# A change to a kernel

A Trainium2 kernel in raw Bass. Each change is traced through the code before it is run; then its result is given, and at the end why.

## The inputs

From the reference program:

~~~python
kernel_name = 'mk_perceiver_d2_seqx_r4_3369b1'
~~~

The reference program's inputs, by name, type and shape:

~~~text
x: float32 [2, 256, 256]
ctx_768: float32 [2, 4096, 192]
L0_xattn_Wq: float32 [256, 1024]
L0_xattn_Wk: float32 [192, 1024]
L0_xattn_Wv: float32 [192, 1024]
L0_xattn_Wo: float32 [1024, 256]
L0_xattn_bo: float32 [256]
L0_xattn_q_down: float32 [256, 32]
L0_xattn_q_up: float32 [32, 1024]
L0_xattn_q_alpha: float32 [1]
L0_xattn_k_down: float32 [192, 32]
L0_xattn_k_up: float32 [32, 1024]
L0_xattn_k_alpha: float32 [1]
L0_xattn_v_down: float32 [192, 32]
L0_xattn_v_up: float32 [32, 1024]
L0_xattn_v_alpha: float32 [1]
L0_xattn_o_down: float32 [1024, 32]
L0_xattn_o_up: float32 [32, 256]
L0_xattn_o_alpha: float32 [1]
L0_xattn_Wk_ipa: float32 [192, 1024]
L0_xattn_Wv_ipa: float32 [192, 1024]
L0_attn_W_in: float32 [1288, 256]
L0_attn_b_in: float32 [1288]
L0_attn_conv_w: float32 [768, 4]
L0_attn_conv_b: float32 [768]
L0_attn_dt_bias: float32 [8]
L0_attn_A_log: float32 [8]
L0_attn_D: float32 [8]
L0_attn_norm_w: float32 [512]
L0_attn_W_out: float32 [256, 512]
L0_attn_b_out: float32 [256]
L0_ffn_gate_w: float32 [8, 256]
L0_ffn_w_gate: float32 [8, 128, 256]
L0_ffn_w_up: float32 [8, 128, 256]
L0_ffn_w_down: float32 [8, 256, 128]
L1_xattn_Wq: float32 [256, 256]
L1_xattn_bq: float32 [256]
L1_xattn_Wk: float32 [192, 256]
L1_xattn_bk: float32 [256]
L1_xattn_Wv: float32 [192, 256]
L1_xattn_bv: float32 [256]
L1_xattn_Wo: float32 [256, 256]
L1_xattn_bo: float32 [256]
L1_xattn_ln_gamma: float32 [256]
L1_xattn_ln_beta: float32 [256]
L1_attn_w_q: float32 [256, 256]
L1_attn_w_k: float32 [256, 256]
L1_attn_w_v: float32 [256, 256]
L1_attn_w_o: float32 [256, 256]
L1_ffn_gate_w: float32 [8, 256]
L1_ffn_beta: float32 [8]
L1_ffn_gate_proj_w: float32 [8, 256, 512]
L1_ffn_up_proj_w: float32 [8, 256, 512]
L1_ffn_down_proj_w: float32 [8, 512, 256]
L1_ffn_shared_gate_w: float32 [1, 256, 512]
L1_ffn_shared_up_w: float32 [1, 256, 512]
L1_ffn_shared_down_w: float32 [1, 512, 256]
~~~

## The kernel

This version passes the check below. Parts that the changes do not touch are left out, as marked.

~~~python
from contextlib import ExitStack
import numpy as np
import concourse.bass as bass
from concourse import mybir
from concourse.alu_op_type import AluOpType as ALU
F32 = mybir.dt.float32
F32R = mybir.dt.float32r
U32 = mybir.dt.uint32
ACT = mybir.ActivationFunctionType
AX = mybir.AxisListType.X
P = 128
B = 2
L = 256
D = 256
T = B * L
TT = T // P
DC = D // P
CD = 192
CB = CD - P
N = 4096
KT = N // P
# ... lines 22 to 29 left out
        self.ones = self.sbuf(ctx, "ones", [P, P])
        self.psum = ctx.enter_context(nc.psum_tensor("psum_banks", [P, 8, BANK], F32))
        self.context_parts = nc.dram_tensor("ctx_parts", (B, 3, P, N), F32, kind="Internal").ap()
    def sbuf(self, ctx, name, shape, dtype=F32, side=None):
        return ctx.enter_context(self.nc.sbuf_tensor(self.unused(name), shape, dtype, side=side or "left"))
    def sem(self, ctx, name, lasting=False):
        semaphore = (self.program if lasting else ctx).enter_context(self.nc.semaphore(self.unused(name)))
        if not lasting:
            assert semaphore.num not in self.counted, "a semaphore that hasn't been cleared since its last use"
            self.counted.add(semaphore.num)
        return semaphore
# ... lines 41 to 46 left out
            def _(pool):
                for first, last in zip(firsts, lasts):
                    pool.sem_clear(range(first, last + 1))
# ... lines 50 to 62 left out
            def _(sp):
                sp.dma_start(core.x[:, :, :],
                             core.args["x"].rearrange("b (t p) d -> p (b t) d", p=P)).then_inc(x_in, 16)
                start_large(sp)
                sp.wait_ge(x_in, 16)
            @block.scalar
            def _(act):
                start_small(act)
            @block.gpsimd
            def _(pool):
                pool.memset(core.ident[:, :], 0.0).then_inc(zeroed, 1)
                pool.memset(core.ones[:, :], 1.0)
                pool.wait_ge(zeroed, 1)
                pool.affine_select(out=core.ident[:, :], in_=core.ident[:, :], compare_op=ALU.not_equal, fill=1.0,
                                   base=0, pattern=[[-1, P]], channel_multiplier=1)
def layernorm_transposed(core, xnT, tag, meanwhile=None, rows=None):
    nc, psum = core.nc, core.psum
# ... lines 80 to 94 left out
            def _(sp):
                if meanwhile:
                    meanwhile(sp)
# ... lines 98 to 114 left out
            def _(act):
                act.wait_ge(has_moments, TT + 1)
                act.activation(std[:, :], moments[:, :, 1], ACT.Sqrt, bias=eps[:, :]).then_inc(has_std, 1)
                act.wait_ge(transposed, TT)
                act.activation(xnT[:, 0, :], psum[:, 0, :], ACT.Copy)
# ... lines 120 to 130 left out
QUADS = H0 // 4
RANK = 32
IPA = 4
SCALE0 = HD0 ** -0.5
CHUNK = 512
CHUNKS = N // CHUNK
STEPS = KT // 2
# ... lines 138 to 170 left out
    nc, psum = core.nc, core.psum
# ... lines 172 to 185 left out
            def _(sp):
                for i, w in enumerate((wk, wv)):
                    sp.wait_ge(lo_ready, 2 * i + 2)
                    sp.dma_start(w_parts[i], w[:, :, :].bitcast(F32)).then_inc(parts_stored, 16)
# ... lines 190 to 228 left out
            def _(act):
                for j, n in enumerate("kv"):
                    out = wk if n == "k" else wv
                    for c in range(2):
                        act.wait_ge(summed, 4 * j + 2 * c + 2)
                        act.activation(out[:, 2 * c, :], raw[n][:, c, :], ACT.Copy).then_inc(hi_ready, 1)
def l0_queries(core, wq, xnT, qT, last, tokens):
    nc, psum = core.nc, core.psum
# ... lines 237 to 241 left out
            def _(sp):
                for dst, src in last.pairs:
                    sp.dma_start(dst, src).then_inc(last.arrived, 16)
                for step in range(tokens.SLOTS):
                    tokens.start(sp, step)
# ... lines 247 to 256 left out
            def _(dve):
                for j in range(PAIRS):
                    dve.wait_ge(q_done, j + 1)
                    dve.tensor_copy(qT[:, j, :], psum[:, j % 4, :]).then_inc(q_kept, 1)
# ... lines 261 to 271 left out
        at = quad % QUADS * QW0
        sp.dma_start(self.wv_q[:, :, :].bitcast(F32), self.w_parts[1, :, :, at:at + QW0]).then_inc(self.wv_in, 16)
def own_half(chunk, parity):
    rows = slice(CB, P) if parity == 0 else slice(0, CB)
# ... lines 276 to 285 left out
    s.arrived = core.sem(ctx, "ipa_in")
    return s
def l0_last_weights_and_context(core, last, qT, p_ipaT, parts_stored, first_w, tokens, started, cA_hi, cA_lo, cB):
    nc, psum = core.nc, core.psum
    HK = H0 * IPA
    G, SLOTS, STEPS_C = tokens.G, tokens.SLOTS, tokens.STEPS
# ... lines 292 to 305 left out
        k_done = core.sem(ctx, "k_ipa_done")
        k_ready = core.sem(ctx, "k_ipa_ready")
        sT_done = core.sem(ctx, "sT_ipa_done")
        sT_kept = core.sem(ctx, "sT_ipa_kept")
        s_done = core.sem(ctx, "s_ipa_done")
# ... lines 311 to 330 left out
            def _(pool):
                pool.memset(k_block[:, :, :, :], 0.0).then_inc(consts, 1)
# ... lines 333 to 467 left out
class ContextLoads:
    G = 4
    SLOTS = 4
    STEPS = KT // G
    def __init__(self, core, ctx, b):
        self.core, self.b = core, b
        self.tok = core.sbuf(ctx, f"ctx_tok_b{b}", [P, self.SLOTS, self.G, 2 * P])
        self.arrived = [core.sem(ctx, f"ctx_arrived{i}_b{b}") for i in range(self.SLOTS)]
    def start(self, sp, step):
        rows = slice(step * self.G * P, (step + 1) * self.G * P)
        slot = step % self.SLOTS
# ... lines 479 to 524 left out
def l0_attention(core, keep, late, first_w, cA_hi, cA_lo, cB, qT, p_ipaT):
    nc, psum = core.nc, core.psum
    QW = 4 * HD0
# ... lines 528 to 530 left out
    SLOTS = 4
# ... lines 532 to 543 left out
        keys = core.sbuf(ctx, "keys", [P, 2, 2, N], F32R)
        values = core.sbuf(ctx, "values", [P, KT, QW])
# ... lines 546 to 552 left out
        probs = core.sbuf(ctx, "probs", [P, SLOTS, 2, 2, L])
        sums = core.sbuf(ctx, "sums", [P, 2, 2, L])
        raw = core.sbuf(ctx, "raw_out", [P, 2, L])
        sem = lambda n: core.sem(ctx, n)
# ... lines 557 to 559 left out
        k_done, v_done = sem("k_done"), sem("v_done")
        k_hi = sem("k_hi")
        k_lo = sem("k_lo")
        v_kept = sem("v_kept")
# ... lines 564 to 572 left out
        s_done = sem("scores_done")
        p_ready = sem("probs_ready")
        pv_done = sem("pv_done")
# ... lines 576 to 1097 left out
        cA_hi = core.sbuf(late, "cA_hi", [P, N], F32R, side="right")
        cA_lo = core.sbuf(late, "cA_lo", [P, N], F32R, side="right")
        cB = core.sbuf(late, "cB", [P, N], F32R, side="right")
# ... lines 1101 to 1117 left out
XT = DIN // P
CT = XT + 2
# ... lines 1120 to 1124 left out
    nc, psum = core.nc, core.psum
    with ExitStack() as ctx:
        turned = core.sem(ctx, tag + "_w_turned")
        kept = [core.sem(ctx, f"{tag}_w_kept{i}") for i in range(2)]
# ... lines 1129 to 1139 left out
            def _(act):
                for i, (src, dst) in enumerate(items):
                    if i % 2 == 0:
                        rows, cols = src.shape
                        act.wait_ge(turned, i + 1)
                        act.activation(dst, psum[0:cols, i % 8, 0:rows], ACT.Copy).then_inc(kept[0], 1)
            @block.vector
            def _(dve):
                for i, (src, dst) in enumerate(items):
                    if i % 2 == 1:
                        rows, cols = src.shape
                        dve.wait_ge(turned, i + 1)
                        dve.tensor_copy(dst, psum[0:cols, i % 8, 0:rows]).then_inc(kept[1], 1)
# ... lines 1153 to 1155 left out
    arrived = [core.sem(ctx, f"{tag}_arrived{i}", lasting=True) for i in range(2)]
# ... lines 1157 to 1162 left out
        def _(sp):
            start(sp, 0)
        @block.scalar
        def _(act):
            start(act, 1)
# ... lines 1168 to 1171 left out
        def _(sp):
            for semaphore, count in loads:
                sp.wait_ge(semaphore, count)
# ... lines 1175 to 1177 left out
    nc, psum = core.nc, core.psum
# ... lines 1179 to 1197 left out
            def _(pool):
                pool.memset(xpad[:, :, :, 0:TAPS - 1], 0.0).then_inc(padded, 1)
# ... lines 1200 to 1263 left out
    nc, psum = core.nc, core.psum
# ... lines 1265 to 1348 left out
            def _(act):
                for u in range(UNITS):
                    act.wait_ge(gap_ready, 2 * u + 2)
                    if u >= 2:
                        act.wait_ge(mix_ready, u - 1)
                    act.activation(decay[:, u % 2, :], gap[:, u % 2, :], ACT.Exp).then_inc(decay_ready, 1)
# ... lines 1355 to 1381 left out
    nc, psum = core.nc, core.psum
    with ExitStack() as ctx:
        sq = core.sbuf(ctx, "y_squared", [P, XT, T])
# ... lines 1385 to 1388 left out
        squared = core.sem(ctx, "y_squared_ready")
# ... lines 1390 to 1397 left out
            def _(pool):
                pool.memset(eps[:, :], SSM_EPS).then_inc(biased, 1)
                for c in range(1, XT, 2):
                    pool.tensor_tensor(s.y[:, c, :], s.y[:, c, :], s.z[:, c, :], ALU.mult).then_inc(gated, 1)
                pool.tensor_tensor(core.x[:, :, :], core.x[:, :, :], s.b_out[:, None, :].to_broadcast([P, TT, D]),
                                   ALU.add).then_inc(biased, 1)
# ... lines 1404 to 1458 left out
    s.arrived = core.sem(ctx, "ssm_arrived", lasting=True)
# ... lines 1460 to 1501 left out
    s.bias = core.sbuf(ctx, tag + "_beta", [P, EX])
    s.arrived = core.sem(ctx, tag + "_gate_in")
# ... lines 1504 to 1510 left out
def route(core, xnT, w, beta, top, weight, tag, sort=None):
    nc, psum = core.nc, core.psum
    with ExitStack() as ctx:
        gate, bias, gate_in, loads = w.gate, w.bias, w.arrived, w.loads
# ... lines 1515 to 1519 left out
        index = core.sbuf(ctx, tag + "_index", [P, TT, 8], U32)
# ... lines 1521 to 1536 left out
            def _(pool):
                pool.iota(number[:, :], pattern=[[1, EX]], base=0, channel_multiplier=0,
                          allow_small_or_imprecise_dtypes=True).then_inc(numbered, 1)
                if sort is not None:
                    sort_constants(pool, sort, numbered)
# ... lines 1542 to 1555 left out
            def _(act):
                act.wait_ge(logit_ready, 1)
                act.activation(e[:, :, :], logit[:, :, :], ACT.Exp, scale=-1.0).then_inc(exp_ready, 1)
# ... lines 1559 to 1616 left out
    s.arrived = core.sem(ctx, "l1w_first_arrived", lasting=True)
# ... lines 1618 to 1625 left out
    nc, psum, a = core.nc, core.psum, core.args
# ... lines 1627 to 1655 left out
                def _(sp):
                    for dst, src in w_l1.pairs:
                        sp.dma_start(dst, src).then_inc(w_l1.arrived, 16)
# ... lines 1659 to 1696 left out
                def _(act):
                    for e in range(EX):
                        act.wait_ge(gate_done, e + 1)
                        if e >= 2:
                            act.wait_ge(hidden_ready, e - 1)
                        act.activation(act_gate[:, e % 2, :], psum[:, 2, :], ACT.Silu).then_inc(silu_ready, 1)
# ... lines 1703 to 1726 left out
MT = M1 // P
# ... lines 1728 to 1731 left out
RAW_SLOTS = 3
# ... lines 1733 to 1744 left out
    s.arrived = [core.sem(ctx, f"moe1_w_arrived{i}", lasting=True) for i in range(RAW_SLOTS)]
# ... lines 1746 to 1759 left out
    s.before = core.sbuf(ctx, "tokens_before", [P, P])
# ... lines 1761 to 1768 left out
    s.slot = core.sbuf(ctx, "choice_slot", [P, CHOICES], U32)
# ... lines 1770 to 1784 left out
def l1_mixture(core, s):
    nc, psum, a = core.nc, core.psum, core.args
    with ExitStack() as ctx:
# ... lines 1788 to 1793 left out
        w_gu, wd, arrived = s.w_gu, s.wd, s.arrived
# ... lines 1795 to 1809 left out
        sem = lambda n: core.sem(ctx, "moe1_" + n)
# ... lines 1811 to 1823 left out
        routed, _ = routed_weights(core)
# ... lines 1825 to 1840 left out
        with nc.Block() as block:
# ... lines 1842 to 2090 left out
            def _(pool):
                def split_down(lot):
                    slot, raw = lot % 2, lot % RAW_SLOTS
# ... lines 2094 to 2110 left out
H1, HD1 = 16, 16
GROUP = 4
GROUPS = H1 // GROUP
GD = GROUP * HD1
VW = HD1 + 1
HEAD_PAIRS = H1 // 2
SCALE1 = HD1 ** -0.5
NORM_EPS = 1e-12
def l1x_queries(core, s, first):
    nc, psum = core.nc, core.psum
    with ExitStack() as ctx:
# ... lines 2122 to 2124 left out
        sq = core.sbuf(ctx, "q1_squared", [P, TT, D])
        ss = core.sbuf(ctx, "q1_sum_squares", [P, TT])
        norm = core.sbuf(ctx, "q1_norm", [P, TT])
# ... lines 2128 to 2132 left out
        squared = core.sem(ctx, "q1_ss_ready")
# ... lines 2134 to 2141 left out
            def _(sp):
                for c in range(C_SLOTS):
                    load_context_parts(sp, core, 0, s.c, c)
                sp.wait_ge(s.arrived, 16 * len(s.pairs))
# ... lines 2146 to 2160 left out
            def _(pool):
                pool.memset(qn[:, :, :, 3, :], 0.0).then_inc(padded, 1)
# ... lines 2163 to 2197 left out
def l1x_weights(core, s, first):
    nc = core.nc
    with ExitStack() as ctx:
        raw = first.raw
        hi = core.sem(ctx, "wkv1_hi")
        with nc.Block() as block:
            @block.sync
            def _(sp):
                with nc.allow_non_contiguous_dma(reason="vectors of a few hundred elements as columns"):
                    for dst, src in s.pairs:
                        sp.dma_start(dst, src).then_inc(s.arrived, 16)
            @block.scalar
            def _(act):
                act.wait_ge(first.arrived, 16 * len(first.pairs))
                for c in range(2):
                    act.activation(s.wkv[:, 2 * c, :], raw[:, c, :, :].rearrange("p k n -> p (k n)"),
                                   ACT.Copy).then_inc(hi, 1)
            @block.vector
            def _(dve):
                for c in range(2):
                    dve.wait_ge(hi, c + 1)
                    dve.tensor_tensor(s.wkv[:, 2 * c + 1, :], raw[:, c, :, :].rearrange("p k n -> p (k n)"),
                                      s.wkv[:, 2 * c, :].bitcast(F32), ALU.subtract)
C_SLOTS = 3
C_PARTS_AT = 210912
def context_part_buffers(core, ctx):
    c = Tiles()
    c.parts = core.nc.alloc_sbuf_tensor_at(core.unused("c1_parts"), [P, 3, C_SLOTS, CHUNK], F32R, offset=C_PARTS_AT)
    c.arrived = [[core.sem(ctx, f"c1_arrived{i}_b{b}") for i in range(C_SLOTS)] for b in range(B)]
    return c
def load_context_parts(sp, core, b, c, n):
# ... lines 2229 to 2240 stand in the diff
        sem = lambda n: core.sem(ctx, n)
        k_done = sem("k1_done")
        k_hi = sem("k1_hi")
        k_lo = sem("k1_lo")
        squared = sem("k1_squared_ready")
        v_done = sem("v1_done")
        v_kept = sem("v1_kept")
        n_done = sem("k1_norms_done")
        n_read = sem("k1_norms_read")
        n_step = sem("k1_norm_step")
        pairs_padded = sem("k_pairs_padded")
        sq_summed = sem("k1_squares_summed")
# ... lines 2253 to 2284 stand in the diff
                                             start=n == 0, stop=n == len(passes) - 1)
                        last.then_inc(k_done, 1)
                def project_values(c, slot):
                    for half in range(2):
                        pe.wait_ge(v_kept, c * 2 + half + 1)
                        for j in range(2):
                            g = 2 * half + j
                            for n, (part, operand) in enumerate(passes):
                                last = pe.matmul(psum[:, 4 + half, j * D:(j + 1) * D], operand[:, slot, g * P:(g + 1) * P],
                                                 s.wkv[:, part, D:2 * D], start=n == 0, stop=n == len(passes) - 1)
                        last.then_inc(v_done, 1)
                def sum_squares(c):
                    pe.wait_ge(sq_summed, c + 1)
                    pe.wait_ge(n_read, c + 1)
# ... lines 2299 to 2301 left out
                    last.then_inc(n_done, 1)
                pe.sem_inc(n_done, 1)
                for c in range(CHUNKS):
                    project_keys(c, c % SLOTS)
                    if c >= 1:
                        sum_squares(c - 1)
                    project_values(c, c % SLOTS)
                sum_squares(CHUNKS - 1)
            @block.scalar
# ... lines 2311 to 2324 stand in the diff
                        keys_hi(c, d)
                    for d in range(2):
                        squares(c, d)
                act.wait_ge(n_read, CHUNKS + 2)
# ... lines 2329 to 2354 stand in the diff
                for c in range(CHUNKS):
                    for d in range(2):
# ... lines 2357 to 2382 stand in the diff
        sem = lambda n: core.sem(ctx, n)
        s_done = sem("scores1_done")
        p_ready = sem("probs1_ready")
        pv_done = sem("pv1_done")
        kept = sem("o1_kept")
# ... lines 2388 to 2405 stand in the diff
                    kt = step % KT
                    act.wait_ge(s_done, step + 1)
                    if step >= PROB_SLOTS:
                        act.wait_ge(pv_done, step - PROB_SLOTS + 1)
                    bank = 2 + 2 * (step % 3)
                    act.activation(probs[:, step % PROB_SLOTS, :, :], psum[:, bank:bank + 2, :].rearrange("p t (a q) -> p (t a) q", q=L),
                                   ACT.Exp, scale=inv_norm[:, kt:kt + 1]).then_inc(p_ready, 1)
# ... lines 2413 to 2442 stand in the diff
                    if step + 2 < STEPS1:
                        scores(step + 2)
                    weigh(step)
def l1x_output(core, s, w_self, w_mixture):
    nc, psum = core.nc, core.psum
    with ExitStack() as ctx:
        inv = core.sbuf(ctx, "o1_inv", [P, TT, H1])
        o = core.sbuf(ctx, "o1", [P, TT, D])
# ... lines 2451 to 2457 left out
        sem = lambda n: core.sem(ctx, n)
# ... lines 2459 to 2461 left out
        with nc.Block() as block:
            @block.sync
            def _(sp):
                for dst, src in w_self.pairs:
                    sp.dma_start(dst, src).then_inc(w_self.arrived, 16)
                _, shared = routed_weights(core)
                fetch_expert(w_mixture, sp, 0, shared, 0)
                clear_slots(w_mixture, sp)
            @block.gpsimd
            def _(pool):
                pool.memset(w_mixture.zeros[:, :], 0.0).then_inc(w_mixture.zeros_ready, 1)
                pool.memset(eps[:, :], LN_EPS).then_inc(qp_biased, 1)
                pool.tensor_tensor(s.Qp[:, :, :], s.Qp[:, :, :], s.bo[:, None, :].to_broadcast([P, TT, D]),
                                   ALU.add).then_inc(qp_biased, 1)
# ... lines 2476 to 2529 left out
            def _(act):
                act.wait_ge(chain, 3 * TT)
                act.wait_ge(qp_biased, 1)
                act.activation(std[:, :], moments[:, :, 1], ACT.Sqrt, bias=eps[:, :]).then_inc(std_ready, 1)
def l1_cross_attention(core, ctx, first):
    s = Tiles()
    s.Qp = core.sbuf(ctx, "Qp", [P, TT, D])
    s.q_parts = core.sbuf(ctx, "q1_parts_turned", [P, HEAD_PAIRS, T], F32R)
    s.wkv = core.sbuf(ctx, "wkv1", [P, SPLITS, 2 * D], F32R)
    s.bk = core.sbuf(ctx, "bk1", [P, DC])
    s.bv = core.sbuf(ctx, "bv1", [P, D])
# ... lines 2541 to 2543 left out
    s.wo = core.sbuf(ctx, "wo1", [P, DC, D])
    s.o_raw = core.sbuf(ctx, "o_raw1", [P, GROUPS, T])
    a = core.args
    s.arrived = core.sem(ctx, "l1w_arrived", lasting=True)
    s.pairs = [(s.bk[:, :], columns(a["L1_xattn_bk"])),
               (s.bv[:, :], broadcast_rows(a["L1_xattn_bv"], P)),
               (s.bo[:, :], broadcast_rows(a["L1_xattn_bo"], P)),
               (s.gamma[:, :], broadcast_rows(a["L1_xattn_ln_gamma"], P)),
# ... lines 2552 to 2570 stand in the diff
def l1_self_attention_weights(core, ctx):
    a, s = core.args, Tiles()
    s.cos = core.sbuf(ctx, "rope_cos_t", [P, 2, HD1])
    s.sin = core.sbuf(ctx, "rope_sin_t", [P, 2, HD1])
    s.raw = core.sbuf(ctx, "self_raw", [P, 4, DC, D])
    s.arrived = core.sem(ctx, "self_w_arrived", lasting=True)
    s.pairs = [(s.raw[:, i, :, :], a[f"L1_attn_w_{n}"].rearrange("(c p) n -> p c n", p=P)) for i, n in enumerate("qkvo")]
    s.pairs += [(s.cos[:, :, :], a["rope_cos"].rearrange("(t p) d -> p t d", p=P)),
                (s.sin[:, :, :], a["rope_sin"].rearrange("(t p) d -> p t d", p=P))]
    s.loads = [(s.arrived, 16 * len(s.pairs))]
    return s
def l1_self_attention(core, s):
    nc, psum = core.nc, core.psum
    with ExitStack() as ctx:
# ... lines 2585 to 2599 left out
        with ExitStack() as mid:
# ... lines 2601 to 2603 left out
            parts = core.sbuf(mid, "qk_self_parts", [P, TT, 2, H1, 4, HD1])
            sem = lambda n: core.sem(mid, n)
            qk_done, v_done, rotated, summed, v_kept = (sem(n) for n in ("qk_done", "vself_done", "qk_rotated_step", "qk_summed", "v_self_kept"))
            hi_ready, hi_spread, lo_ready, padded = (sem(n) for n in ("qk_self_hi_ready", "qk_self_hi_spread", "qk_self_lo_ready", "qk_self_padded"))
            turned, kept = sem("qk_self_turned"), [sem("qk_self_kept_act"), sem("qk_self_kept_dve")]
# ... lines 2609 to 2614 left out
            with nc.Block() as block:
# ... lines 2616 to 2675 left out
                def _(dve):
# ... lines 2677 to 2688 left out
                    def split(t):
                        whole = qk[:, t, :].rearrange("p (h d) -> p h d", d=HD1)
# ... lines 2691 to 2706 left out
        QT = L // P
# ... lines 2708 to 2711 left out
        probs = core.sbuf(ctx, "self_probs", [P, 4, GROUP, L])
        neg_max = core.sbuf(ctx, "self_neg_max", [P, TT, HEAD_PAIRS, 2])
        neg_turned = core.sbuf(ctx, "self_neg_max_turned", [H1, T], F32R)
        o_raw = core.sbuf(ctx, "self_o_raw", [P, GROUPS, T])
# ... lines 2716 to 2718 left out
        sem = lambda n: core.sem(ctx, n)
        s_done, max_ready, neg_ready, p_ready, pv_done, kept, inv_ready, o_ready, back, o_turned, oT_ready, y_done = (
# ... lines 2721 to 2724 left out
        SLOTS = 3
        def bank_of(i):
            return 2 + 2 * (i % SLOTS)
        with nc.Block() as block:
# ... lines 2729 to 2737 left out
            def _(pe):
                def scores(i):
                    item, bank = items[i], bank_of(i)
                    if i >= SLOTS:
                        other = items[i - SLOTS]
# ... lines 2743 to 2749 left out
                    else:
                        kind, b, x, y = item
                        g, at = (y, x) if kind == "top" else (x, y)
                        if kind == "exp":
                            pe.wait_ge(neg_in[b], 16 * HEAD_PAIRS)
                        tile, whole = slice(b * L + at * P, b * L + (at + 1) * P), slice(b * L, (b + 1) * L)
# ... lines 2756 to 2847 left out
        stored = core.sem(ctx, "stored")
        with nc.Block() as block:
            @block.sync
            def _(sp):
                sp.dma_start(out.rearrange("b (t p) d -> p (b t) d", p=P), core.x[:, :, :]).then_inc(stored, 16)
                sp.wait_ge(stored, 16)
def perceiver(nc, args, out):
    with ExitStack() as ctx:
        core = Core(nc, ctx, args)
# ... lines 2857 to 2882 left out
    for name, value in {**inputs, "rope_cos": cos, "rope_sin": sin}.items():
        value = np.ascontiguousarray(value)
# ... lines 2885 to 2890 left out
~~~

## The check

Each version is built for the chip and then run in the instruction-level simulator with its race detector on. The run must end, and the outputs must be finite and agree with the reference within bounds. A version can fail by a data race, a semaphore race, a deadlock, NaN or inf, wrong values, a read of memory that it has not written, or a refusal by the build. The simulator fills memory that was never written with NaN and refuses most reads of bytes that still belong to an earlier tile.

## Change 1, to the kernel above

~~~diff
--- before.py
+++ after.py
@@ -2229,12 +2229,25 @@
     for i in range(3):
         sp.dma_start(c.parts[:, i, n % C_SLOTS, :].bitcast(F32),
                      core.context_parts[b, i, :, n * CHUNK:(n + 1) * CHUNK]).then_inc(c.arrived[b][n % C_SLOTS], 16)
-def l1x_keys_values(core, b, s, keys, values, inv_norm, k_ready):
+K_SLOTS = 2
+def keep_values_half(dve, core, s, b, c, half, bank, v_done, v_kept):
+    dve.wait_ge(v_done, c * 2 + half + 1)
+    for j in range(2):
+        last = dve.tensor_tensor(
+            s.values[b][:, :, bass.ds(c * 4 + 2 * half + j, 1), :, 0:HD1].rearrange("p g a h d -> p (g a) h d"),
+            core.psum[:, bank, j * D:(j + 1) * D].rearrange("p (g h d) -> p g h d", h=GROUP, d=HD1),
+            s.bv[:, :].rearrange("p (g h d) -> p g h d", h=GROUP, d=HD1), ALU.add)
+    last.then_inc(v_kept, 1)
+def store_keys(sp, s, b, c, stored):
+    sp.dma_start(s.k_parts[b, :, :, :, c * CHUNK:(c + 1) * CHUNK].rearrange("a d p n -> p a d n"),
+                 s.k_staged[:, c % K_SLOTS, :, :, :].bitcast(F32)).then_inc(stored[c % K_SLOTS], 16)
+def l1x_keys_values(core, s, inv_norm, k_ready, stored):
     nc, psum = core.nc, core.psum
     G = 4
     SLOTS = C_SLOTS
+    staged = s.k_staged
     cA_hi, cA_lo, cB = (s.c.parts[:, i, :, :] for i in range(3))
-    arrived = s.c.arrived[b]
+    arrived = s.c.arrived[0]
     with ExitStack() as ctx:
         sq = core.sbuf(ctx, "k1_squared", [P, 2, CHUNK])
         norm = core.sbuf(ctx, "k1_norm", [P, KT])
@@ -2253,32 +2266,34 @@
         with nc.Block() as block:
             @block.gpsimd
             def _(pool):
-                pool.memset(values[:, :, :, :, HD1], 1.0)
-                pool.memset(s.values_flat[:, GROUPS * KT * GROUP * VW:], 0.0)
-                if b == 0:
-                    for half in range(2):
-                        pool.memset(s.k_pairs[:, half, :, :].bitcast(F32), 0.0).then_inc(pairs_padded, 1)
+                for b in range(B):
+                    pool.memset(s.values[b][:, :, :, :, HD1], 1.0)
+                    pool.memset(s.values_flat[b][:, GROUPS * KT * GROUP * VW:], 0.0)
+                for half in range(2):
+                    pool.memset(s.k_pairs[:, half, :, :].bitcast(F32), 0.0).then_inc(pairs_padded, 1)
                 for c in range(CHUNKS):
                     pool.wait_ge(squared, c * 2 + 4)
                     pool.tensor_tensor(sq[:, 0, :], sq[:, 0, :], sq[:, 1, :], ALU.add).then_inc(sq_summed, 1)
             @block.sync
             def _(sp):
-                for c in range(SLOTS, CHUNKS):
-                    sp.wait_ge(v_done, 2 * (c - SLOTS + 1))
-                    load_context_parts(sp, core, b, s.c, c)
-                    if c == CHUNKS // 2 + 2:
-                        if b == 0:
-                            sp.wait_ge(pairs_padded, 2)
-                        sp.wait_ge(k_hi, CHUNKS * 2)
-                        sp.wait_ge(k_lo, CHUNKS * 2 + 4)
-                        load_key_pairs(sp, s, keys, 0, 0, k_ready)
+                for c in range(CHUNKS):
+                    sp.wait_ge(k_lo, 2 * c + 4)
+                    store_keys(sp, s, 0, c, stored)
+                    if c + SLOTS < CHUNKS:
+                        sp.wait_ge(v_done, 2 * (c + 1))
+                        load_context_parts(sp, core, 0, s.c, c + SLOTS)
+                    if c == CHUNKS // 2:
+                        sp.wait_ge(pairs_padded, 2)
+                        for slot in range(K_SLOTS):
+                            sp.wait_ge(stored[slot], CHUNKS // 2 // K_SLOTS * 16)
+                        load_key_pairs(sp, s, 0, 0, 0, k_ready)
             @block.tensor
             def _(pe):
                 passes = ((0, cA_hi), (1, cA_hi), (0, cA_lo), (2, cB), (3, cB))
                 def project_keys(c, slot):
                     pe.wait_ge(arrived[slot], (c // SLOTS + 1) * 48)
                     for d in range(2):
-                        pe.wait_ge(k_lo, c * 4 + 2 * d + 2)
+                        pe.wait_ge(k_lo, c * 2 + d + 1)
                         pe.wait_ge(squared, c * 2 + d + 1)
                         for n, (part, operand) in enumerate(passes):
                             last = pe.matmul(psum[:, 2 + d, :], s.wkv[:, part, d * P:(d + 1) * P], operand[:, slot, :],
@@ -2311,14 +2326,14 @@
             def _(act):
                 act.sem_inc(squared, 2)
                 def keys_hi(c, d):
+                    if c >= K_SLOTS:
+                        act.wait_ge(stored[c % K_SLOTS], c // K_SLOTS * 16)
                     act.wait_ge(k_done, c * 2 + d + 1)
-                    for half in range(2):
-                        rows = slice(GD * half, GD * (half + 1))
-                        act.activation(keys[rows, 2 * d + half, bass.ds(c * CHUNK, CHUNK)], psum[rows, 2 + d, :],
-                                       ACT.Identity, bias=s.bk[rows, d:d + 1]).then_inc(k_hi, 1)
+                    act.activation(staged[:, c % K_SLOTS, 0, d, :], psum[:, 2 + d, :], ACT.Identity,
+                                   bias=s.bk[:, d:d + 1]).then_inc(k_hi, 1)
                 def squares(c, d):
                     act.wait_ge(n_done, c + 1)
-                    act.wait_ge(k_lo, c * 4 + 2 * d + 6)
+                    act.wait_ge(k_lo, c * 2 + d + 3)
                     act.activation(sq[:, d, :], psum[:, 2 + d, :], ACT.Square, bias=s.bk[:, d:d + 1]).then_inc(squared, 1)
                 for c in range(CHUNKS):
                     for d in range(2):
@@ -2329,26 +2344,14 @@
                 act.activation(norm[:, :], inv_norm[:, :], ACT.Sqrt).then_inc(n_step, 1)
             @block.vector
             def _(dve):
-                dve.sem_inc(k_lo, 4)
+                dve.sem_inc(k_lo, 2)
                 dve.sem_inc(v_kept, 2)
                 dve.sem_inc(n_read, 2)
                 def keys_lo(c, d):
-                    for half in range(2):
-                        rows, other = slice(GD * half, GD * (half + 1)), slice(GD * (1 - half), GD * (2 - half))
-                        dve.wait_ge(k_hi, c * 4 + 2 * d + half + 1)
-                        cols = bass.ds(c * CHUNK, CHUNK)
-                        dve.scalar_tensor_tensor(keys[other, 2 * d + half, cols], psum[rows, 2 + d, :],
-                                                 s.bk[rows, d:d + 1], keys[rows, 2 * d + half, cols].bitcast(F32),
-                                                 ALU.add, ALU.subtract).then_inc(k_lo, 1)
-                def keep_values(c):
-                    for half in range(2):
-                        dve.wait_ge(v_done, c * 2 + half + 1)
-                        for j in range(2):
-                            last = dve.tensor_tensor(
-                                values[:, :, bass.ds(c * G + 2 * half + j, 1), :, 0:HD1].rearrange("p g a h d -> p (g a) h d"),
-                                psum[:, 4 + half, j * D:(j + 1) * D].rearrange("p (g h d) -> p g h d", h=GROUP, d=HD1),
-                                s.bv[:, :].rearrange("p (g h d) -> p g h d", h=GROUP, d=HD1), ALU.add)
-                        last.then_inc(v_kept, 1)
+                    dve.wait_ge(k_hi, c * 2 + d + 1)
+                    dve.scalar_tensor_tensor(staged[:, c % K_SLOTS, 1, d, :], psum[:, 2 + d, :], s.bk[:, d:d + 1],
+                                             staged[:, c % K_SLOTS, 0, d, :].bitcast(F32), ALU.add,
+                                             ALU.subtract).then_inc(k_lo, 1)
                 def keep_norms(c):
                     dve.wait_ge(n_done, c + 2)
                     dve.tensor_copy(inv_norm[:, bass.ds(c * G, G)], psum[:, 6 + c % 2, 0:G]).then_inc(n_read, 1)
@@ -2357,26 +2360,241 @@
                         keys_lo(c, d)
                     if c >= 1:
                         keep_norms(c - 1)
-                    keep_values(c)
+                    for half in range(2):
+                        keep_values_half(dve, core, s, 0, c, half, 4 + half, v_done, v_kept)
                 keep_norms(CHUNKS - 1)
                 dve.wait_ge(n_step, 1)
                 dve.tensor_scalar(norm[:, :], norm[:, :], NORM_EPS, None, ALU.max).then_inc(n_step, 1)
                 dve.wait_ge(n_step, 2)
                 dve.reciprocal(inv_norm[:, :], norm[:, :])
 HT = KT // 2
-PAIR_COPIES = 3 * GROUP
-def load_key_pairs(sp, s, keys, g, half, k_ready):
+PAIR_COPIES = 2 * 3
+HALVES = 2 * GROUPS
+STEPS1 = GROUPS * KT
+def load_key_pairs(sp, s, b, g, half, k_ready):
     cols = slice(half * HT * P, (half + 1) * HT * P)
+    for r in range(2):
+        for i, part in enumerate((0, 1, 0)):
+            to = GD * r + HD1 * i
+            rows = s.k_parts[b, part, g // 2, GD * (g % 2):GD * (g % 2 + 1), cols]
+            sp.dma_start(s.k_pairs[to:to + HD1, half, :, :].bitcast(F32),
+                         rows.rearrange("(t r w) n -> r w t n", r=2, w=HD1)[r, :, :, :]).then_inc(k_ready[half], 16)
+def score_products(pe, core, s, b, step, bank):
+    g, kt = step // KT, step % KT
+    half, at = kt // HT, kt % HT * P
+    for pair in range(2):
+        for h in range(2):
+            rows = slice(GD * h, GD * (h + 1))
+            last = pe.matmul(core.psum[:, bank + h, pair * L:(pair + 1) * L], s.k_pairs[rows, half, pair, at:at + P],
+                             s.q_parts[rows, 2 * g + pair, b * L:(b + 1) * L], start=True, stop=True)
+    return last
+def weigh_products(pe, core, s, b, step, probs):
+    g, kt = step // KT, step % KT
     for r in range(GROUP):
-        hi, lo = GD * (g % 2) + HD1 * r, GD * (1 - g % 2) + HD1 * r
-        for i, row in enumerate((hi, lo, hi)):
-            to = GD * (r % 2) + HD1 * i
-            sp.dma_start(s.k_pairs[to:to + HD1, half, r // 2, :].bitcast(F32),
-                         keys[row:row + HD1, g, cols].bitcast(F32)).then_inc(k_ready[half], 16)
-def l1x_attention(core, b, s, keys, inv_norm, k_ready):
+        at = ((g * KT + kt) * GROUP + r) * VW
+        last = pe.matmul(core.psum[32 * r:32 * r + 32, g % 2, 0:L], s.values_flat[b][:, at:at + 32],
+                         probs[:, r % 2 * 2 + r // 2, :], start=kt == 0, stop=kt == KT - 1, tile_position=(0, 32 * r))
+    return last
+KV_FROM, KV_TO = 6, 123
+KEY_PASSES = 5
+KV_TILES = ("key0", "value0", "norm", "key1", "value1")
+PIECES_OF_TILE = {"key0": 5, "key1": 5, "norm": 4, "value0": 10, "value1": 10}
+PIECE_COST = {"key0": 18, "key1": 18, "norm": 18, "value0": 10, "value1": 10}
+def next_row_pieces():
+    pieces = []
+    for c in range(CHUNKS + 1):
+        for kind in KV_TILES:
+            if (kind == "norm" and c >= 1) or (kind != "norm" and c < CHUNKS):
+                pieces += [(kind, c - (kind == "norm"), n) for n in range(PIECES_OF_TILE[kind])]
+    whole = sum(PIECE_COST[kind] for kind, c, n in pieces)
+    of_step = {step: [] for step in range(STEPS1)}
+    spent = 0
+    for piece in pieces:
+        of_step[KV_FROM + spent * (KV_TO - KV_FROM) // whole].append(piece)
+        spent += PIECE_COST[piece[0]]
+    return of_step
+def kv_bank(kind, c):
+    return 6 + (5 * (c + (kind == "norm")) + KV_TILES.index(kind)) % 2
+def l1x_attention_and_next_keys(core, s, inv_norm, k_ready, stored):
     nc, psum = core.nc, core.psum
-    HALVES = 2 * GROUPS
-    STEPS1 = GROUPS * KT
+    G = 4
+    SLOTS = C_SLOTS
+    staged = s.k_staged
+    cA_hi, cA_lo, cB = (s.c.parts[:, i, :, :] for i in range(3))
+    arrived = s.c.arrived[1]
+    pieces = next_row_pieces()
+    last_step = {(kind, c): step for step in pieces for kind, c, n in pieces[step]}
+    with ExitStack() as ctx:
+        PROB_SLOTS = 3
+        probs = core.sbuf(ctx, "probs1", [P, PROB_SLOTS, GROUP, L])
+        sq = core.sbuf(ctx, "k1_squared", [P, 2, 2, CHUNK])
+        norm = core.sbuf(ctx, "k1_norm", [P, KT])
+        sem = lambda n: core.sem(ctx, n)
+        s_done = sem("scores1_done")
+        p_ready = sem("probs1_ready")
+        pv_done = sem("pv1_done")
+        kept = sem("o1_kept")
+        k_done = sem("next_k1_done")
+        k_hi = sem("next_k1_hi")
+        k_lo = sem("next_k1_lo")
+        squared = sem("next_k1_squared_ready")
+        sq_summed = sem("next_k1_squares_summed")
+        v_done = sem("next_v1_done")
+        v_kept = sem("next_v1_kept")
+        n_done = sem("next_k1_norms_done")
+        n_read = sem("next_k1_norms_read")
+        n_step = sem("next_k1_norm_step")
+        with nc.Block() as block:
+            @block.sync
+            def _(sp):
+                for c in range(SLOTS):
+                    load_context_parts(sp, core, 1, s.c, c)
+                for slot in range(K_SLOTS):
+                    sp.wait_ge(stored[0][slot], CHUNKS // K_SLOTS * 16)
+                load_key_pairs(sp, s, 0, 0, 1, k_ready[0])
+                for n in range(HALVES):
+                    sp.wait_ge(k_lo, 2 * n + 2)
+                    store_keys(sp, s, 1, n, stored[1])
+                    if n + SLOTS < CHUNKS:
+                        sp.wait_ge(v_done, 2 * n + 2)
+                        load_context_parts(sp, core, 1, s.c, n + SLOTS)
+                    sp.wait_ge(pv_done, (n + 1) * HT)
+                    if n + 2 < HALVES:
+                        load_key_pairs(sp, s, 0, (n + 2) // 2, n % 2, k_ready[0])
+                    else:
+                        for slot in range(K_SLOTS):
+                            sp.wait_ge(stored[1][slot], CHUNKS // 2 // K_SLOTS * (n % 2 + 1) * 16)
+                        load_key_pairs(sp, s, 1, 0, n % 2, k_ready[1])
+            @block.gpsimd
+            def _(pool):
+                for c in range(CHUNKS):
+                    pool.wait_ge(squared, c * 2 + 2)
+                    pool.tensor_tensor(sq[:, c % 2, 0, :], sq[:, c % 2, 0, :], sq[:, c % 2, 1, :],
+                                       ALU.add).then_inc(sq_summed, 1)
+            @block.vector
+            def _(dve):
+                def keep_keys(c, d):
+                    kept_hi, kept_lo = (staged[:, c % K_SLOTS, part, d, :] for part in range(2))
+                    bank = kv_bank(f"key{d}", c)
+                    if c >= K_SLOTS:
+                        dve.wait_ge(stored[1][c % K_SLOTS], c // K_SLOTS * 16)
+                    dve.wait_ge(k_done, c * 2 + d + 1)
+                    dve.tensor_scalar(kept_hi, psum[:, bank, :], s.bk[:, d:d + 1], None, ALU.add).then_inc(k_hi, 1)
+                    dve.wait_ge(k_hi, c * 2 + d + 1)
+                    dve.scalar_tensor_tensor(kept_lo, psum[:, bank, :], s.bk[:, d:d + 1], kept_hi.bitcast(F32), ALU.add,
+                                             ALU.subtract).then_inc(k_lo, 1)
+                def keep_norms(c):
+                    dve.wait_ge(n_done, c + 1)
+                    dve.tensor_copy(inv_norm[1][:, bass.ds(c * G, G)], psum[:, kv_bank("norm", c), 0:G]).then_inc(n_read, 1)
+                def keep_output(g):
+                    dve.wait_ge(pv_done, (g + 1) * KT)
+                    dve.tensor_copy(s.o_raw[:, g, 0:L], psum[:, g % 2, 0:L]).then_inc(kept, 1)
+                for c in range(CHUNKS):
+                    for d in range(2):
+                        keep_keys(c, d)
+                        keep_values_half(dve, core, s, 1, c, d, kv_bank(f"value{d}", c), v_done, v_kept)
+                        if c >= 1 and d == 0:
+                            keep_norms(c - 1)
+                    if c % 2 == 1 and c < CHUNKS - 1:
+                        keep_output(c // 2)
+                keep_norms(CHUNKS - 1)
+                dve.wait_ge(n_step, 1)
+                dve.tensor_scalar(norm[:, :], norm[:, :], NORM_EPS, None, ALU.max).then_inc(n_step, 1)
+                dve.wait_ge(n_step, 2)
+                dve.reciprocal(inv_norm[1][:, :], norm[:, :])
+                keep_output(GROUPS - 1)
+            @block.scalar
+            def _(act):
+                def weights(step):
+                    act.wait_ge(s_done, step + 1)
+                    if step >= PROB_SLOTS:
+                        act.wait_ge(pv_done, step - PROB_SLOTS + 1)
+                    bank = 2 + 2 * (step % 2)
+                    act.activation(probs[:, step % PROB_SLOTS, :, :], psum[:, bank:bank + 2, :].rearrange("p t (a q) -> p (t a) q", q=L),
+                                   ACT.Exp, scale=inv_norm[0][:, step % KT:step % KT + 1]).then_inc(p_ready, 1)
+                def squares(c, d):
+                    if c >= 2:
+                        act.wait_ge(n_done, c - 1)
+                    act.wait_ge(k_lo, c * 2 + d + 1)
+                    act.activation(sq[:, c % 2, d, :], psum[:, kv_bank(f"key{d}", c), :], ACT.Square,
+                                   bias=s.bk[:, d:d + 1]).then_inc(squared, 1)
+                for step in range(STEPS1):
+                    weights(step)
+                    for c in range(CHUNKS):
+                        for d in range(2):
+                            if step == last_step[f"key{d}", c] + 2:
+                                squares(c, d)
+                act.wait_ge(n_read, CHUNKS)
+                act.activation(norm[:, :], inv_norm[1][:, :], ACT.Sqrt).then_inc(n_step, 1)
+            @block.tensor
+            def _(pe):
+                passes = ((0, cA_hi), (1, cA_hi), (0, cA_lo), (2, cB), (3, cB))
+                def scores(step):
+                    if step % KT % HT == 0:
+                        pe.wait_ge(k_ready[0][step % KT // HT], (step // KT + 1) * PAIR_COPIES * 16)
+                    if step >= 2:
+                        pe.wait_ge(p_ready, step - 1)
+                    score_products(pe, core, s, 0, step, 2 + 2 * (step % 2)).then_inc(s_done, 1)
+                def weigh(step):
+                    pe.wait_ge(p_ready, step + 1)
+                    if step % KT == 0 and step >= 2 * KT:
+                        pe.wait_ge(kept, step // KT - 1)
+                    weigh_products(pe, core, s, 0, step, probs[:, step % PROB_SLOTS, :, :]).then_inc(pv_done, 1)
+                def project_keys(c, d, n):
+                    part, operand = passes[n]
+                    if n == 0 and d == 0:
+                        pe.wait_ge(arrived[c % SLOTS], (c // SLOTS + 1) * 48)
+                    if n == 0 and d == 1:
+                        pe.wait_ge(v_kept, 2 * c + 1)
+                    elif n == 0 and c >= 1:
+                        pe.wait_ge(k_lo, 2 * c)
+                        pe.wait_ge(squared, 2 * c)
+                    out = pe.matmul(psum[:, kv_bank(f"key{d}", c), :], s.wkv[:, part, d * P:(d + 1) * P],
+                                    operand[:, c % SLOTS, :], start=n == 0, stop=n == KEY_PASSES - 1)
+                    if n == KEY_PASSES - 1:
+                        out.then_inc(k_done, 1)
+                def sum_squares(c, n):
+                    if n == 0:
+                        pe.wait_ge(sq_summed, c + 1)
+                        pe.wait_ge(k_lo, min(2 * c + 3, 2 * CHUNKS))
+                        pe.wait_ge(squared, min(2 * c + 3, 2 * CHUNKS))
+                    out = pe.matmul(psum[:, kv_bank("norm", c), n:n + 1], sq[:, c % 2, 0, n * P:(n + 1) * P],
+                                    core.ones[:, 0:1], start=True, stop=True)
+                    if n == G - 1:
+                        out.then_inc(n_done, 1)
+                def project_values(c, half, n):
+                    j, (part, operand) = n // KEY_PASSES, passes[n % KEY_PASSES]
+                    g = 2 * half + j
+                    if n == 0 and c == 0 and half == 1:
+                        pe.wait_ge(k_lo, 1)
+                        pe.wait_ge(squared, 1)
+                    elif n == 0 and half == 1:
+                        pe.wait_ge(n_read, c)
+                    elif n == 0 and c >= 1:
+                        pe.wait_ge(v_kept, 2 * c)
+                    out = pe.matmul(psum[:, kv_bank(f"value{half}", c), j * D:(j + 1) * D],
+                                    operand[:, c % SLOTS, g * P:(g + 1) * P], s.wkv[:, part, D:2 * D],
+                                    start=n % KEY_PASSES == 0, stop=n % KEY_PASSES == KEY_PASSES - 1)
+                    if n == 2 * KEY_PASSES - 1:
+                        out.then_inc(v_done, 1)
+                def project(piece):
+                    kind, c, n = piece
+                    if kind in ("key0", "key1"):
+                        project_keys(c, int(kind == "key1"), n)
+                    if kind == "norm":
+                        sum_squares(c, n)
+                    if kind in ("value0", "value1"):
+                        project_values(c, int(kind == "value1"), n)
+                scores(0)
+                scores(1)
+                for step in range(STEPS1):
+                    if step + 2 < STEPS1:
+                        scores(step + 2)
+                    weigh(step)
+                    for piece in pieces[step]:
+                        project(piece)
+def l1x_attention(core, s, inv_norm, k_ready):
+    nc, psum = core.nc, core.psum
     with ExitStack() as ctx:
         PROB_SLOTS = 3
         probs = core.sbuf(ctx, "probs1", [P, PROB_SLOTS, GROUP, L])
@@ -2388,18 +2606,14 @@
         with nc.Block() as block:
             @block.sync
             def _(sp):
-                for n in range(1, HALVES):
-                    if n >= 2:
-                        sp.wait_ge(pv_done, (n - 1) * HT)
-                    load_key_pairs(sp, s, keys, n // 2, n % 2, k_ready)
-                    if n == 1 and b + 1 < B:
-                        for c in range(C_SLOTS):
-                            load_context_parts(sp, core, b + 1, s.c, c)
+                for n in range(2, HALVES):
+                    sp.wait_ge(pv_done, (n - 1) * HT)
+                    load_key_pairs(sp, s, 1, n // 2, n % 2, k_ready)
             @block.vector
             def _(dve):
                 for g in range(GROUPS):
                     dve.wait_ge(pv_done, (g + 1) * KT)
-                    dve.tensor_copy(s.o_raw[:, g, b * L:(b + 1) * L], psum[:, g % 2, 0:L]).then_inc(kept, 1)
+                    dve.tensor_copy(s.o_raw[:, g, L:2 * L], psum[:, g % 2, 0:L]).then_inc(kept, 1)
             @block.scalar
             def _(act):
                 for step in range(STEPS1):
@@ -2413,30 +2627,16 @@
             @block.tensor
             def _(pe):
                 def scores(step):
-                    g, kt = step // KT, step % KT
-                    half, at = kt // HT, kt % HT * P
-                    if kt % HT == 0:
-                        pe.wait_ge(k_ready[half], (g + 1) * PAIR_COPIES * 16)
+                    if step % KT % HT == 0:
+                        pe.wait_ge(k_ready[step % KT // HT], (step // KT + 1) * PAIR_COPIES * 16)
                     if step >= 3:
                         pe.wait_ge(p_ready, step - 2)
-                    for pair in range(2):
-                        for h in range(2):
-                            rows = slice(GD * h, GD * (h + 1))
-                            last = pe.matmul(psum[:, 2 + 2 * (step % 3) + h, pair * L:(pair + 1) * L],
-                                             s.k_pairs[rows, half, pair, at:at + P],
-                                             s.q_parts[rows, 2 * g + pair, b * L:(b + 1) * L], start=True, stop=True)
-                    last.then_inc(s_done, 1)
+                    score_products(pe, core, s, 1, step, 2 + 2 * (step % 3)).then_inc(s_done, 1)
                 def weigh(step):
-                    g, kt = step // KT, step % KT
                     pe.wait_ge(p_ready, step + 1)
-                    if kt == 0 and g >= 2:
-                        pe.wait_ge(kept, g - 1)
-                    for r in range(GROUP):
-                        at = ((g * KT + kt) * GROUP + r) * VW
-                        last = pe.matmul(psum[32 * r:32 * r + 32, g % 2, 0:L], s.values_flat[:, at:at + 32],
-                                         probs[:, step % PROB_SLOTS, r % 2 * 2 + r // 2, :], start=kt == 0, stop=kt == KT - 1,
-                                         tile_position=(0, 32 * r))
-                    last.then_inc(pv_done, 1)
+                    if step % KT == 0 and step >= 2 * KT:
+                        pe.wait_ge(kept, step // KT - 1)
+                    weigh_products(pe, core, s, 1, step, probs[:, step % PROB_SLOTS, :, :]).then_inc(pv_done, 1)
                 scores(0)
                 scores(1)
                 for step in range(STEPS1):
@@ -2552,19 +2752,21 @@
                (s.beta[:, :], broadcast_rows(a["L1_xattn_ln_beta"], P)),
                (s.wo[:, :, :], a["L1_xattn_Wo"].rearrange("(c p) n -> p c n", p=P))]
     s.c = context_part_buffers(core, ctx)
+    s.k_parts = core.nc.dram_tensor("k1_parts", (B, 2, DC, P, N), F32, kind="Internal").ap()
     l1x_weights(core, s, first)
     l1x_queries(core, s, first)
     with ExitStack() as big:
-        keys = core.sbuf(big, "keys1", [P, GROUPS, N], F32R)
-        s.values_flat = core.sbuf(big, "values1", [P, GROUPS * KT * GROUP * VW + 16])
-        values = s.values_flat[:, 0:GROUPS * KT * GROUP * VW].rearrange("p (g k h d) -> p g k h d", g=GROUPS, k=KT, h=GROUP)
-        inv_norm = core.sbuf(big, "k1_inv_norm", [P, KT])
+        s.k_staged = core.sbuf(big, "keys1_staged", [P, K_SLOTS, 2, DC, CHUNK], F32R)
+        s.values_flat = [core.sbuf(big, f"values1_b{b}", [P, GROUPS * KT * GROUP * VW + 16]) for b in range(B)]
+        s.values = [flat[:, 0:GROUPS * KT * GROUP * VW].rearrange("p (g k h d) -> p g k h d", g=GROUPS, k=KT, h=GROUP)
+                    for flat in s.values_flat]
+        inv_norm = [core.sbuf(big, f"k1_inv_norm_b{b}", [P, KT]) for b in range(B)]
         s.k_pairs = core.sbuf(big, "k_pairs", [P, 2, 2, N // 2], F32R)
-        for b in range(B):
-            with ExitStack() as each:
-                k_ready = [core.sem(each, f"k_pairs_ready{half}_b{b}") for half in range(2)]
-                l1x_keys_values(core, b, s, keys, values, inv_norm, k_ready)
-                l1x_attention(core, b, s, keys, inv_norm, k_ready)
+        k_ready = [[core.sem(big, f"k_pairs_ready{half}_b{b}") for half in range(2)] for b in range(B)]
+        stored = [[core.sem(big, f"k_parts_stored{slot}_b{b}") for slot in range(K_SLOTS)] for b in range(B)]
+        l1x_keys_values(core, s, inv_norm[0], k_ready[0], stored[0])
+        l1x_attention_and_next_keys(core, s, inv_norm, k_ready, stored)
+        l1x_attention(core, s, inv_norm[1], k_ready[1])
     later = l1_self_attention_weights(core, ctx), l1_mixture_weights(core, ctx)
     l1x_output(core, s, *later)
     return later
~~~

### Trace

1. The hunks in order.
- Hunk 1: K_SLOTS, keep_values_half and store_keys are added; l1x_keys_values now serves b=0 only and works through s.k_staged.
- Hunk 2: memsets cover both rows' values; SP stores each chunk to k_parts and loads the first pairs at c == 4; k_lo thresholds change.
- Hunks 3-5: keys_hi, squares, keys_lo and keep_values are rewritten.
- Hunk 6: load_key_pairs reads DRAM with 6 copies; a middle block combines attention of b=0 with keys of b=1, on banks 0-1, 2-5 and 6-7.
- Hunks 7-8: l1x_attention becomes b=1 only.
- Hunk 9: k_parts, two value buffers, k_ready and stored are created.

2. Space. The big tiles were 65536+34880+128+32768 = 133312 bytes and become 16384+69760+256+32768 = 119168. The middle block adds 12288+8192+128 = 20608, giving 139776. The old attention stood at 133312+12288 = 145600, so the peak falls.

3. Layout of keys. staged is [P, slot, part, d, 512]. store_keys turns DRAM "a d p n" into "p a d n", [128,2,2,512] on both sides. The load takes 64 rows at GD*(g%2) of d = g//2; row t*32+r*16+w is head 2t+r. It goes to partition GD*r+16*i, pair t, as before. Parts (0,1,0) match hi, lo, hi. Shapes are [16,2,2048] on both sides. Six copies give 96 per load, matching PAIR_COPIES*16.

4. First block counts. `dve.sem_inc(k_lo, 2)`; PE for chunk c, d waits c*2+d+1, which is the lo of chunk c-1 in the same bank. At c=7, d=1 that is 16 = 2+14. squares waits 2c+d+3, its own lo. SP waits 2c+4, both lo parts. keys_hi for c=2 waits stored[0] >= 16 and for c=7 stored[1] >= 48; keys_lo follows through k_hi. Slots within this block are protected. At c=4, `stored[slot]` >= 32 means chunks 0-3, which are columns 0..2047. Store 4 starts only after store 2 completed, so the sum is unambiguous.

5. Banks 6 and 7 in the middle. c=0: key0 6, value0 7, key1 7, value1 6. c=1: key0 7, value0 6, norm0 7, key1 6, value1 7. Does each writer wait for the former reader? key1(0) waits v_kept 1; value1(0) waits k_lo 1 and squared 1; key0(1) waits 2 and 2; value0(1) waits v_kept 2; norm0 waits k_lo 3 and squared 3; key1(1) waits v_kept 3; value1(1) waits n_read 1. The final norm(7) has index 42, bank 6, after key1(7), and waits 16 and 16. ACT reads a key bank only after k_lo, so DVE and ACT do not meet there. The accumulation groups in a bank are consecutive, never interleaved.

6. sq has two slots. squares(c) waits n_done c-1, thus norm(c-2); Pool waits squared 2c+2; PE waits sq_summed c+1. Closed.

7. Can DVE's keep_output block the pieces? The total cost is 380+7*452+72 = 3616 over 117 steps. After c=5, DVE waits pv_done 96. The last key0(6) piece is at cost 2712, or 87.75, step 93, so ACT runs squares(6,0) at step 95, after weights(95). Thus weigh(95) can finish, DVE resumes and k_lo reaches 13. norm(5) starts at cost 2830, step 97. For c=3, squares(4,0) comes at 66, beyond 63; for c=1, squares(2,0) at 37, beyond 31. No cycle. The last key1(7) piece is in step 116, so squares run at 118, inside the loop.

8. SP in the middle. Iteration n needs at most chunk n complete, at about step 18.3+14.6n, before the pairs are needed at PE iteration 30+16n. n=0: 18 against 30; n=5: at most 91 against 110. Load n+2 waits pv_done (n+1)*16, the last use of that half. At n=6 stored[1] >= 32 covers chunks 0-3; at n=7, 64 covers all. Context slot n is reloaded after v_done 2n+2. Closed.

9. Scores and probabilities. scores(step) waits p_ready step-1 before reusing two banks; weights(step) waits pv_done step-2 for three probs slots. Output bank reuse at step 64 waits kept 1 and at 96 waits kept 2. The last block's k_ready[1] starts from the loads at n=6 and 7, and its own loads begin at n=2. Operands: tensor_scalar has one PSUM input and a [P,1] scalar, output SBUF; Pool touches only SBUF. Legal.

10. staged across the block boundary: who waits for the last stores of b=0 before b=1 overwrites the slots? In the first block, ACT's last waits are stored[0] and stored[1] >= 48, which cover stores 4 and 5. Stores 6 and 7, which would bring both to 64, have no waiter there. In the middle block the wait to 64 is on SP:
`sp.wait_ge(stored[0][slot], CHUNKS // K_SLOTS * 16)`.
DVE has only `if c >= K_SLOTS: dve.wait_ge(stored[1]...)`. For c=0 it waits k_done 1 and writes `kept_hi` in slot 0, bytes that store 6 reads; c=1 does the same with store 7.

11. Is there an indirect order? k_done comes from PE, which waits arrived[0] >= 48, but SP issues those context loads before its stored wait. PE's scores(0) waits k_ready[0][0], issued in the first block at c=4, before store 6. k_ready[0][1], issued after the stored wait, is first waited for at scores(16), in PE iteration 14; key0(0) is in steps 6 to 8. So no semaphore path exists. A Block boundary joins engines; the printed code itself adds `sp.wait_ge(stored, 16)` before a block ends, which suggests that boundary does not await DMAs. The Trainium skill's DMA page says nothing but the completion semaphore is the author's ordering, although on one engine's queue a later completion implies an earlier read has finished. That may protect the silicon bytes here, while it is no semaphore order.

12. Weighing. Values, banks, counts and progress close. The one open access is DVE's write of staged slots 0 and 1 in the middle block against the DMA reads of stores 6 and 7. In time the stores are probably long finished, so values would be right; a detector that follows semaphores should report a data race. The doubt is whether queue order or the block's end counts as ordering.

Verdict before the run: it fails with a data race (chance of passing: 42 in 100).

### Result

The version passed the check. It also gave the right result on a Trainium2 chip.

## Why change 1 passed

A near version failed with a semaphore race:

~~~text
SemaphoreRace: Activation (I-15863) waits for semaphore $134 k_parts_stored_b0 >= 16, which can be met by SP (I-15449) (incremented it to 16) and also by SP (I-15455) (incremented it to 32): on hardware the wait may pass after either.
~~~

From that version to this one (the hunks that bear on the fault; 6 others are left out):

~~~diff
--- before.py
+++ after.py
@@ -2241,5 +2241,5 @@
 def store_keys(sp, s, b, c, stored):
     sp.dma_start(s.k_parts[b, :, :, :, c * CHUNK:(c + 1) * CHUNK].rearrange("a d p n -> p a d n"),
-                 s.k_staged[:, c % K_SLOTS, :, :, :].bitcast(F32)).then_inc(stored, 16)
+                 s.k_staged[:, c % K_SLOTS, :, :, :].bitcast(F32)).then_inc(stored[c % K_SLOTS], 16)
 def l1x_keys_values(core, s, inv_norm, k_ready, stored):
     nc, psum = core.nc, core.psum
@@ -2285,5 +2285,6 @@
                     if c == CHUNKS // 2:
                         sp.wait_ge(pairs_padded, 2)
-                        sp.wait_ge(stored, CHUNKS // 2 * 16)
+                        for slot in range(K_SLOTS):
+                            sp.wait_ge(stored[slot], CHUNKS // 2 // K_SLOTS * 16)
                         load_key_pairs(sp, s, 0, 0, 0, k_ready)
             @block.tensor
@@ -2327,5 +2328,5 @@
                 def keys_hi(c, d):
                     if c >= K_SLOTS:
-                        act.wait_ge(stored, (c - K_SLOTS + 1) * 16)
+                        act.wait_ge(stored[c % K_SLOTS], c // K_SLOTS * 16)
                     act.wait_ge(k_done, c * 2 + d + 1)
                     act.activation(staged[:, c % K_SLOTS, 0, d, :], psum[:, 2 + d, :], ACT.Identity,
@@ -2449,5 +2450,6 @@
                 for c in range(SLOTS):
                     load_context_parts(sp, core, 1, s.c, c)
-                sp.wait_ge(stored[0], CHUNKS * 16)
+                for slot in range(K_SLOTS):
+                    sp.wait_ge(stored[0][slot], CHUNKS // K_SLOTS * 16)
                 load_key_pairs(sp, s, 0, 0, 1, k_ready[0])
                 for n in range(HALVES):
@@ -2461,5 +2463,6 @@
                         load_key_pairs(sp, s, 0, (n + 2) // 2, n % 2, k_ready[0])
                     else:
-                        sp.wait_ge(stored[1], CHUNKS // 2 * (n % 2 + 1) * 16)
+                        for slot in range(K_SLOTS):
+                            sp.wait_ge(stored[1][slot], CHUNKS // 2 // K_SLOTS * (n % 2 + 1) * 16)
                         load_key_pairs(sp, s, 1, 0, n % 2, k_ready[1])
             @block.gpsimd
@@ -2475,5 +2478,5 @@
                     bank = kv_bank(f"key{d}", c)
                     if c >= K_SLOTS:
-                        dve.wait_ge(stored[1], (c - K_SLOTS + 1) * 16)
+                        dve.wait_ge(stored[1][c % K_SLOTS], c // K_SLOTS * 16)
                     dve.wait_ge(k_done, c * 2 + d + 1)
                     dve.tensor_scalar(kept_hi, psum[:, bank, :], s.bk[:, d:d + 1], None, ALU.add).then_inc(k_hi, 1)
@@ -2760,5 +2764,5 @@
         s.k_pairs = core.sbuf(big, "k_pairs", [P, 2, 2, N // 2], F32R)
         k_ready = [[core.sem(big, f"k_pairs_ready{half}_b{b}") for half in range(2)] for b in range(B)]
-        stored = [core.sem(big, f"k_parts_stored_b{b}") for b in range(B)]
+        stored = [[core.sem(big, f"k_parts_stored{slot}_b{b}") for slot in range(K_SLOTS)] for b in range(B)]
         l1x_keys_values(core, s, inv_norm[0], k_ready[0], stored[0])
         l1x_attention_and_next_keys(core, s, inv_norm, k_ready, stored)
~~~

The delicate place is the reuse of the two `k_staged` slots while SP is still reading them out. SP can issue the store of chunk 1 after `sp.wait_ge(k_lo, 2 * c + 4)` without waiting for the store of chunk 0.

The near version counted both on one semaphore. Its message says Activation's wait for `k_parts_stored_b0 >= 16` can be met by I-15449 or I-15455, likely the stores of chunks 0 and 1. The Trainium skill's DMA page gives the hardware reason: completions of two DMAs in flight on one semaphore can mix.

Here `.then_inc(stored[c % K_SLOTS], 16)` is paired with `act.wait_ge(stored[c % K_SLOTS], c // K_SLOTS * 16)`. Store c+2 needs lo parts that follow that wait, so each semaphore has one store in flight. DVE's row-1 wait does the same.

At the block boundary, the row-0 stores of chunks 6 and 7 precede the row-1 context loads on SP. PE waits `arrived[c % SLOTS]` at 48, and DVE waits `k_done` before writing slot 0. The DMA page says that, within one queue of one engine, a later completion implies that earlier reads have finished. With 128 partitions outermost, stores and loads both use 16 engines. Whether the checker credits this or the block's end is not shown.

The trace in hindsight. Steps 11 and 12 went wrong. Step 11 set aside `pe.wait_ge(arrived[c % SLOTS], (c // SLOTS + 1) * 48)` because "SP issues those context loads before its stored wait". The order that matters is against the stores, and those are issued earlier, in the first block.

The chain was printed: stores of chunks 6 and 7, then `load_context_parts(sp, core, 1, s.c, c)`, then `arrived`, `k_done` and `keep_keys`. Step 11 even cited the rule on finished reads, then called the result "no semaphore order". The hazard is only a write after a read, and the full `arrived` count carries that rule to DVE. Step 12 assumed that a detector would ignore it, and also that the block's end orders nothing. It had no support for the first, and for the second only step 11's inference from `sp.wait_ge(stored, 16)`.

Step 4 reached the right property for the first block. Step 8, which uses the row-1 counts 32 and 64, did not prove it for the row-1 semaphores, although the same slot wait on DVE provides it. Step 1 misnumbers the hunks: the diff has eight, `load_key_pairs` and the middle block are in the fifth, the sixth and seventh change `l1x_attention`, and the eighth creates `k_parts`, the two value buffers, `k_ready` and `stored`. The space, bank and progress counts in steps 2, 5 and 7 recount correctly.

To carry over. When a staging slot is reused after an outgoing DMA, check for one semaphore per slot in flight, or that each increment a wait does not count is ordered after that wait or after the increments it counts. For a pure write-after-read, also follow the completion of later DMAs on the same queue and the same engines before calling the read unordered.
